# Sinusoidal-feature running memory followed by a top-two mixture of experts

A Trainium2 kernel in raw Bass, and a series of changes to it. Each change is traced through the code, then its result is given.

The kernel runs in phases: `setup`, `memory`, and `mixture`, where the last projects, routes tokens to experts, runs the routed experts and finishes with a normalisation. Each phase opens its own on-chip buffers and semaphores in an `ExitStack` and gives each engine it uses its own instruction stream. In `routed`, GpSimd gathers `ROWS` tokens per tile, the tensor engine runs `turn`, `up` and `down`, the scalar engine runs `high`, `rectified` and `squared`, and the vector engine supplies weights, low parts and the output copy. Gather, weight and output buffers have `U` = 4 slots, while `xs`, `px`, `ph`, `rel`, `hid` and `po` have two, chosen by `u % 2`. Counting semaphores order the engines: a consumer waits for the producer's count for its tile, and a producer waits for the count that shows the slot's former tile has been consumed.

## The inputs

The reference program's inputs, by name, type and shape:

~~~text
L0_attn_x: float32 [4, 1024, 128]
L0_attn_W_in: float32 [128, 416]
L0_attn_conv_k: float32 [4, 1, 160]
L0_attn_theta: float32 [1, 1, 32, 4, 8]
L0_attn_decay_slopes: float32 [28]
L0_attn_anchor_slopes: float32 [4]
L0_attn_score_scale: float32 [32]
L0_attn_W_re: float32 [4, 4]
L0_attn_W_im: float32 [4, 4]
L0_attn_norm_scale: float32 [8]
L0_attn_W_out: float32 [128, 128]
L0_ffn_router_w: float32 [8, 128]
L0_ffn_w_fc: float32 [8, 512, 128]
L0_ffn_w_proj: float32 [8, 128, 512]
L0_ffn_shared_fc: float32 [512, 128]
L0_ffn_shared_proj: float32 [128, 512]
~~~

## The kernel

This version passes the check below. Parts that the changes do not touch are left out, as marked.

~~~python
from contextlib import ExitStack
import concourse.bass as bass
from concourse import mybir
ALU = mybir.AluOpType
ACT = mybir.ActivationFunctionType
AX = mybir.AxisListType
F32 = mybir.dt.float32
F32R = mybir.dt.float32r
I32 = mybir.dt.int32
U32 = mybir.dt.uint32
P = 128
D = 128
B, L = 4, 1024
TPB = L // P
NT = B * TPB
K, H, M, KQ = 32, 4, 8, 4
REP = K // KQ
KH = K * H
HM = H * M
NF = KH * M
TAPS = 4
HALO = TAPS - 1
E, FF = 8, 512
FC = FF // P
NE = E + 1
GT = 4
NG = NT // GT
NTOK = B * L
ROWS = 128
TILES = (2 * NTOK + E * (ROWS - 1)) // ROWS
SLOTS = TILES * ROWS // P
ROUND = 12582912.0
TURN = 6.283185
HALF_PI = 1.5707963267948966
EPS = 1e-5
def build(nc, x, W_in, conv_k, theta, decay_slopes, anchor_slopes, score_scale, W_re, W_im,
          norm_scale, W_out, router_w, w_fc, w_proj, shared_fc, shared_proj, tables, out):
    ctx = ExitStack()
    def sb(name, shape, dt=F32, c=ctx):
        return c.enter_context(nc.sbuf_tensor(name, shape, dt))
    def ps(name, shape, c):
        return c.enter_context(nc.psum_tensor(name, shape, F32))
    with ctx:
        x_tok = sb("x_tok", [P, NT + 1, D])
        xT = sb("xT", [P, 2, B, HALO + L + P], F32R)
        y_all = sb("y_all", [P, NT, KH])
        p_tok = sb("p_tok", [P, TPB, B, K])
        inv_den = sb("inv_den", [P, TPB, B, K])
        ident = sb("ident", [P, P])
        tri = sb("tri", [P, P])
        wconv = sb("wconv", [P, 2, TAPS, KH], F32R)
        wq = sb("wq", [P, 2, 2 * KQ * HM], F32R)
        thblk = sb("thblk", [P, 2, NF], F32R)
        w_out = sb("w_out", [P, D])
        routerT = sb("routerT", [P, E])
        half_pi = sb("half_pi", [P, 1])
        rows = sb("rows", [P, P + NT])
        x1_dram = nc.dram_tensor("x1_scratch", (NTOK, D), F32, kind="Internal").ap()
        pick_dram = nc.dram_tensor("pick_scratch", (2 * NTOK, D), F32, kind="Internal").ap()
        setup(nc, x, W_in, conv_k, theta, decay_slopes, anchor_slopes, score_scale, W_re, W_im,
              norm_scale, W_out, router_w, tables, x_tok, xT, p_tok, inv_den, ident, tri, wconv, wq,
              thblk, w_out, routerT, half_pi, rows)
        memory(nc, xT, y_all, p_tok, inv_den, tri, wconv, wq, thblk, half_pi)
        mixture(nc, x_tok, y_all, ident, tri, rows, w_out, routerT, w_fc, w_proj, shared_fc, shared_proj,
                x1_dram, pick_dram, out)
def setup(nc, x, W_in, conv_k, theta, decay_slopes, anchor_slopes, score_scale, W_re, W_im,
          norm_scale, W_out, router_w, tables, x_tok, xT, p_tok, inv_den, ident, tri, wconv, wq,
          thblk, w_out, routerT, half_pi, rows):
    with ExitStack() as c:
        def sb(name, shape, dt=F32):
            return c.enter_context(nc.sbuf_tensor("setup_" + name, shape, dt))
        def ps(name, shape):
            return c.enter_context(nc.psum_tensor("setup_" + name, shape, F32))
        def sem(name):
            return c.enter_context(nc.semaphore("setup_" + name))
        TOTAL = KH + K + 2 * KQ * HM
# ... lines 77 to 127 left out
        N_SMALL = 3 * B + B + 2 + 2 + 3
# ... lines 129 to 215 left out
            def link(ins):
                n[0] += 1
                ins.then_inc(dchain, 1)
                dve.wait_ge(dchain, n[0])
# ... lines 220 to 308 left out
def memory(nc, xT, y_all, p_tok, inv_den, tri, wconv, wq, thblk, half_pi):
    with ExitStack() as c:
        def sb(name, shape, dt=F32):
            return c.enter_context(nc.sbuf_tensor("memory_" + name, shape, dt))
        def ps(name, shape):
            return c.enter_context(nc.psum_tensor("memory_" + name, shape, F32))
        def sem(name):
            return c.enter_context(nc.semaphore("memory_" + name))
# ... lines 317 to 326 left out
        last_rows = sb("last_rows", [P, B, 2 * NF])
        ph = ps("ph", [P, NF])
        nsum = ps("nsum", [P, 2 * NF])
        pk = ps("pk", [P, P])
# ... lines 331 to 351 left out
        def steps(eng, front, body):
            front()
            body(0, True, False)
            with eng.Fori(1, TPB - 1) as step:
                body(step, False, False)
            body(TPB - 1, False, True)
        def ahead(step, b, n):
            return (step, b + n) if b + n < B else (step + 1, b + n - B)
        @block.tensor
        def _(pe):
# ... lines 362 to 373 left out
            def phases(step, b, lead=False):
# ... lines 375 to 384 left out
                for h in range(2):
                    for n, (a, w) in enumerate(((0, 0), (1, 0), (0, 1))):
                        last = nc.tensor.matmul(ph[:, h * 512:(h + 1) * 512], k_st[:, s, a, :],
                                                thblk[:, w, h * 512:(h + 1) * 512], start=(n == 0), stop=(n == 2))
                last.then_inc(ph_done, 1)
            def sums(step, b, first):
# ... lines 391 to 394 left out
                for h in range(2):
                    if not (first and b == 0):
                        pe.wait_ge(prod_done, 2 * i - 1 + h)
                        pe.wait_ge(rows_kept, 2 * i - 1 + h)
# ... lines 399 to 403 left out
            def front():
                for b in range(3):
                    values(0, b, True)
                    if b < 2:
                        phases(0, b, True)
            def body(step, first, last):
                for b in range(B):
                    if not (last and b + 2 >= B):
                        phases(*ahead(step, b, 2))
                    if not (last and b + 3 >= B):
                        values(*ahead(step, b, 3))
                    sums(step, b, first)
            steps(pe, front, body)
        @block.scalar
        def _(act):
            def k_part(step, b, lead=False):
                i, s = B * step + b, b % 2
                act.wait_ge(k_done, i + 1)
                if not lead or b >= 2:
                    act.wait_ge(ph_done, i - 1)
                nc.scalar.copy(k_st[:, s, 0, :], pk[:]).then_inc(k_high, 1)
            def rounding(step, b, lead=False):
                i, s = B * step + b, b % 2
                act.wait_ge(ph_done, i + 1)
                if not lead:
                    act.wait_ge(frac_done, i - 1)
                nc.scalar.activation(rounded[:, s, :], ph[:], ACT.Copy, bias=ROUND).then_inc(rnd_done, 1)
                act.wait_ge(q_done, i + 1)
                if not (lead or isinstance(step, int) and step == 0):
                    act.wait_ge(prod_done, 2 * i - 6)
                nc.scalar.copy(query[:, b, :], pq[:]).then_inc(q_kept, 1)
            def sine(step, b, lead=False):
                i, s = B * step + b, b % 2
                act.wait_ge(frac_done, i + 1)
                nc.scalar.activation(afrac[:, s, :], frac[:, s, :], ACT.Abs).then_inc(abs_done, 1)
                if not lead:
                    act.wait_ge(wfeat_done, i - 1)
                nc.scalar.activation(feat[:, s, 0, :], frac[:, s, :], ACT.Sin, scale=TURN)
            def cosine(step, b):
                i, s = B * step + b, b % 2
                act.wait_ge(abs_done, i + 1)
                nc.scalar.activation(feat[:, s, 1, :], afrac[:, s, :], ACT.Sin, scale=-TURN,
                                     bias=half_pi[:]).then_inc(feat_done, 1)
            def rows(step, b, h, first):
                i = B * step + b
                if not first:
                    act.wait_ge(carried[b], 16 * step)
                act.wait_ge(prod_done, 2 * i + 1 + h)
                nc.scalar.copy(last_rows[96:P, b, h * NF:(h + 1) * NF], nsum[96:P, h * NF:(h + 1) * NF]
                               ).then_inc(rows_kept, 1)
            def front():
                for b in range(3):
                    k_part(0, b, True)
                    if b < 2:
                        rounding(0, b, True)
                        sine(0, b, True)
                        cosine(0, b)
            def body(step, first, last):
                for b in range(B):
                    if not (last and b + 2 >= B):
                        rounding(*ahead(step, b, 2))
                    if not (last and b + 3 >= B):
                        k_part(*ahead(step, b, 3))
                    if not (last and b + 2 >= B):
                        sine(*ahead(step, b, 2))
                    rows(step, b, 0, first)
                    if not (last and b + 2 >= B):
                        cosine(*ahead(step, b, 2))
                    rows(step, b, 1, first)
            steps(act, front, body)
        @block.vector
        def _(dve):
            def x_part(step, b, lead=False):
                i, s = B * step + b, b % 2
                if not lead or b >= 2:
                    dve.wait_ge(q_done, i - 1)
                nc.vector.tensor_copy(x_st[:, s], xT[:, :, b, bass.ds(step * P + HALO, P)].bitcast(F32)
                                      ).then_inc(x_ready, 1)
            def k_part(step, b, lead=False):
                i, s = B * step + b, b % 2
                dve.wait_ge(k_high, i + 1)
                nc.vector.tensor_tensor(k_st[:, s, 1, :], pk[:], k_st[:, s, 0, :].bitcast(F32), ALU.subtract
                                        ).then_inc(k_low, 1)
            def fraction(step, b, lead=False):
                i, s = B * step + b, b % 2
                dve.wait_ge(rnd_done, i + 1)
                if not lead:
                    dve.wait_ge(feat_done, i - 1)
                nc.vector.scalar_tensor_tensor(frac[:, s, :], rounded[:, s, :], -ROUND, ph[:],
                                               ALU.add, ALU.subtract).then_inc(frac_done, 1)
            def read_out(step, b, first):
                i, s = B * step + b, b % 2
                dve.wait_ge(q_kept, i + 1)
                if not (first and b == 0):
                    dve.wait_ge(red_done, i)
                for h in range(2):
# ... lines 500 to 505 left out
                dve.wait_ge(prod_done, 2 * i + 2)
                if not (first and b == 0):
                    dve.wait_ge(y_done, i)
                nc.vector.tensor_reduce(y_raw[:], prod[:].rearrange("p h (c m) -> p c h m", m=M), AX.XY, ALU.add
# ... lines 510 to 516 left out
            def front():
                for b in range(3):
                    x_part(0, b, True)
                    k_part(0, b, True)
                    if b < 2:
                        fraction(0, b, True)
            def body(step, first, last):
                for b in range(B):
                    if not (last and b + 2 >= B):
                        fraction(*ahead(step, b, 2))
                    if not (last and b + 3 >= B):
# ... lines 528 to 555 left out
def mixture(nc, x_tok, y_all, ident, tri, rows, w_out, routerT, w_fc, w_proj, shared_fc, shared_proj,
            x1_dram, pick_dram, out):
    with ExitStack() as ctx:
        w1 = ctx.enter_context(nc.sbuf_tensor("w1", [P, 2, NE, FF], F32R))
        w2 = ctx.enter_context(nc.sbuf_tensor("w2", [P, NE, FC, D], F32))
        logits = ctx.enter_context(nc.sbuf_tensor("logits", [P, NT, E], F32))
        weight = ctx.enter_context(nc.sbuf_tensor("weight", [P, 2, NT], F32))
        take = ctx.enter_context(nc.sbuf_tensor("take", [P, SLOTS + ROWS // P], U32))
        put = ctx.enter_context(nc.sbuf_tensor("put", [P, SLOTS], U32))
        expert = ctx.enter_context(nc.sbuf_tensor("expert", [1, TILES], I32))
# ... lines 566 to 570 left out
def project(nc, x_tok, y_all, ident, w_out, routerT, w_fc, w_proj, shared_fc, shared_proj, w1, w2,
            logits, x1_dram):
    with ExitStack() as c:
        def sb(name, shape, dt=F32):
            return c.enter_context(nc.sbuf_tensor("project_" + name, shape, dt))
        def ps(name, shape):
            return c.enter_context(nc.psum_tensor("project_" + name, shape, F32))
        def sem(name):
            return c.enter_context(nc.semaphore("project_" + name))
# ... lines 580 to 590 left out
        xs = sb("xs", [P, 2, 2, GT * P], F32R)
        rel = sb("rel", [P, FC, GT * P])
        hid = sb("hid", [P, FC, GT * P])
        pw = [ps(f"pw{m}", [P, 512]) for m in range(2)]
        pa = ps("pa", [P, 512])
# ... lines 596 to 619 left out
        log_kept = sem("log_kept")
        up_done = sem("up_done")
        rel_done = sem("rel_done")
        hid_done = sem("hid_done")
        hid_act = sem("hid_act")
        down_done = sem("down_done")
        acc_done = sem("acc_done")
        stored = [sem(f"stored{i}") for i in range(2)]
# ... lines 628 to 639 left out
            def load(n, s, fc, pj):
                sp.dma_start(w_nat[:, s, 0], fc.rearrange("(c p) d -> p c d", p=P)).then_inc(w_in[s], 16)
                sp.dma_start(w_nat[:, s, 1].rearrange("p c d -> p (c d)"), pj).then_inc(w_in[s], 16)
            def front():
                load(0, 1, shared_fc, shared_proj)
                load(1, 0, w_fc[0], w_proj[0])
# ... lines 646 to 657 left out
        def _(pe):
            def turn(n, s, arrived, first=False):
                pe.wait_ge(w_in[s], arrived)
                for m in range(2):
                    if not first:
                        if m == 0:
                            pe.wait_ge(w_low, n)
                        else:
                            pe.wait_ge(w_kept, 2 * n)
                    for q in range(FC):
                        last = nc.tensor.transpose(pw[m][:, q * P:(q + 1) * P], w_nat[:, s, m, q, :], ident[:])
                    last.then_inc(turned, 1)
            def turn_y(g):
                pe.wait_ge(sy_ready, g + 1)
                if not (isinstance(g, int) and g == 0):
                    pe.wait_ge(res_done, g)
                for t in range(GT):
                    last = nc.tensor.transpose(pa[:, t * P:(t + 1) * P], sy[:, t * KH:(t + 1) * KH], ident[:])
                last.then_inc(yT_done, 1)
            def proj(g):
                pe.wait_ge(yT_kept, g + 1)
                for t in range(GT):
                    last = nc.tensor.matmul(pa[:, t * D:(t + 1) * D], syT[:, t, :], w_out[:], start=True, stop=True)
                last.then_inc(proj_done, 1)
            def turn_x(g, s):
                pe.wait_ge(xn_done, g + 1)
                for t in range(GT):
                    last = nc.tensor.transpose(pb[:, t * P:(t + 1) * P], xn[:, s, t, :], ident[:])
                last.then_inc(xnT_done, 1)
            def route_x(g):
                pe.wait_ge(xnT_kept, g + 1)
                if not (isinstance(g, int) and g == 0):
                    pe.wait_ge(log_kept, g)
                for t in range(GT):
                    last = nc.tensor.matmul(pl[:, t * E:(t + 1) * E], xnT[:, t, :], routerT[:], start=True, stop=True)
                last.then_inc(log_done, 1)
            def up(g, s, q, first):
                if q == 0:
                    pe.wait_ge(xs_done, g + 1)
                if not (first and q < 2):
                    pe.wait_ge(rel_done, g * FC + q - 1)
                for m, (a, w) in enumerate(((0, 0), (1, 0), (0, 1))):
                    last = nc.tensor.matmul(phid[q % 2][:], w1[:, w, E, q * P:(q + 1) * P], xs[:, s, a, :],
                                            start=(m == 0), stop=(m == 2))
                last.then_inc(up_done, 1)
            def down(g, first):
                pe.wait_ge(hid_done, (g + 1) * (FC - 1))
                pe.wait_ge(hid_act, g + 1)
                if not first:
                    pe.wait_ge(acc_done, g)
                for t in range(GT):
                    for q in range(FC):
                        last = nc.tensor.matmul(pout[:, t * D:(t + 1) * D], hid[:, q, t * P:(t + 1) * P],
                                                w2[:, E, q, :], start=(q == 0), stop=(q == FC - 1))
                last.then_inc(down_done, 1)
            def front():
                turn(0, 1, 32, True)
                turn_y(0)
                proj(0)
                turn_y(1)
                turn_x(0, 0)
                proj(1)
                route_x(0)
            def body(g, s, left):
                for q in range(FC):
                    up(g, s, q, isinstance(g, int) and g == 0)
                if left > 1:
                    turn_y(g + 2)
# ... lines 726 to 730 left out
                if left:
                    route_x(g + 1)
                down(g, isinstance(g, int) and g == 0)
            groups(pe, front, body)
        @block.scalar
        def _(act):
            def keep(n, e):
                act.wait_ge(turned, 2 * n + 1)
                nc.scalar.copy(w1[:, 0, bass.ds(e, 1), :].rearrange("p o f -> p (o f)"), pw[0][:]).then_inc(w_kept, 1)
                act.wait_ge(turned, 2 * n + 2)
                nc.scalar.copy(w2[:, bass.ds(e, 1)].rearrange("p o c d -> p (o c d)"), pw[1][:]).then_inc(w_kept, 1)
            def keep_y(g):
                act.wait_ge(yT_done, g + 1)
                nc.scalar.copy(syT[:].rearrange("p t c -> p (t c)"), pa[:]).then_inc(yT_kept, 1)
            def root(g):
                act.wait_ge(var_done, g + 1)
                nc.scalar.activation(std[:], mv[:, :, 1], ACT.Sqrt, bias=eps[:]).then_inc(std_done, 1)
            def keep_x(g, first):
                act.wait_ge(xnT_done, g + 1)
                if not first:
                    act.wait_ge(log_done, g)
                    act.wait_ge(xs_done, g)
                nc.scalar.copy(xnT[:].rearrange("p t c -> p (t c)"), pb[:]).then_inc(xnT_kept, 1)
            def relu(g, q, first):
                act.wait_ge(up_done, g * FC + q + 1)
                if q == 0 and not first:
                    act.wait_ge(down_done, g)
                nc.scalar.activation(rel[:, q, :], phid[q % 2][:], ACT.Relu).then_inc(rel_done, 1)
            def square(g):
                act.wait_ge(rel_done, g * FC + FC)
                nc.scalar.activation(hid[:, FC - 1, :], rel[:, FC - 1, :], ACT.Square).then_inc(hid_act, 1)
            def silu(n):
                v = y_all[:, n * GT:(n + 1) * GT, :]
                nc.scalar.activation(v, v, ACT.Silu).then_inc(silu_done, 1)
            def front():
                silu(0)
                silu(1)
                keep_y(0)
                for n in range(2, NG):
                    silu(n)
                keep(0, E)
                root(0)
                keep_y(1)
                keep_x(0, True)
                root(1)
            def body(g, s, left):
                for q in range(FC):
                    relu(g, q, isinstance(g, int) and g == 0)
                if left > 1:
                    keep_y(g + 2)
# ... lines 781 to 788 left out
        def _(pool):
            def body(g, s, left):
                for q in range(FC - 1):
                    pool.wait_ge(rel_done, g * FC + q + 1)
                    nc.gpsimd.tensor_tensor(hid[:, q, :], rel[:, q, :], rel[:, q, :], ALU.mult
                                            ).then_inc(hid_done, 1)
            groups(pool, lambda: None, body)
        @block.vector
        def _(dve):
            nc.vector.memset(eps[:], EPS)
            def low(n, e):
                dve.wait_ge(w_kept, 2 * n + 1)
                nc.vector.tensor_tensor(w1[:, 1, bass.ds(e, 1), :].rearrange("p o f -> p (o f)"), pw[0][:],
                                        w1[:, 0, bass.ds(e, 1), :].rearrange("p o f -> p (o f)").bitcast(F32),
                                        ALU.subtract).then_inc(w_low, 1)
            def take_y(g, first):
                if first:
                    dve.wait_ge(silu_done, 1)
                else:
                    dve.wait_ge(silu_done, 2 if isinstance(g, int) and g == 1 else NG)
                    dve.wait_ge(yT_done, g)
                nc.vector.tensor_copy(sy[:], y_all[:, bass.ds(g * GT, GT), :].rearrange("p t c -> p (t c)")
# ... lines 811 to 827 left out
            def invert(g):
                dve.wait_ge(std_done, g + 1)
                nc.vector.reciprocal(rstd[:], std[:]).then_inc(rstd_done, 1)
            def normalise(g, s):
                dve.wait_ge(rstd_done, g + 1)
                if not (isinstance(g, int) and g < 2):
                    dve.wait_ge(stored[s], 8 * (g - s))
                    dve.wait_ge(acc_done, g - 1)
# ... lines 836 to 839 left out
            def split(g, s):
                dve.wait_ge(xnT_kept, g + 1)
                xv = xnT[:].rearrange("p t c -> p (t c)")
                nc.vector.tensor_copy(xs[:, s, 0, :], xv).then_inc(xs_high, 1)
                dve.wait_ge(xs_high, g + 1)
                nc.vector.tensor_tensor(xs[:, s, 1, :], xv, xs[:, s, 0, :].bitcast(F32), ALU.subtract
                                        ).then_inc(xs_done, 1)
            def keep_logits(g):
                dve.wait_ge(log_done, g + 1)
                nc.vector.tensor_copy(logits[:, bass.ds(g * GT, GT), :].rearrange("p t e -> p (t e)"), pl[:]
                                      ).then_inc(log_kept, 1)
            def front():
                take_y(0, True)
                take_y(1, False)
                measure(0, True)
                low(0, E)
                invert(0)
                normalise(0, 0)
                split(0, 0)
                measure(1, False)
                invert(1)
                normalise(1, 1)
                keep_logits(0)
            def body(g, s, left):
# ... lines 864 to 872 left out
                if left > 1:
                    invert(g + 2)
                dve.wait_ge(down_done, g + 1)
                nc.vector.tensor_tensor(y_all[:, bass.ds(g * GT, GT), :].rearrange("p t c -> p (t c)"), pout[:],
                                        xn[:, s].rearrange("p t c -> p (t c)"), ALU.add).then_inc(acc_done, 1)
# ... lines 878 to 880 left out
def route(nc, logits, tri, rows, weight, take, put, expert):
    TP = 8
    TURNS = 2 * NT // TP
    COLS = SLOTS + SLOTS % 2
    MOST = NTOK // ROWS
    with ExitStack() as c:
        def sb(name, shape, dt=F32):
            return c.enter_context(nc.sbuf_tensor("route_" + name, shape, dt))
        def ps(name, shape):
            return c.enter_context(nc.psum_tensor("route_" + name, shape, F32))
        def sem(name):
            return c.enter_context(nc.semaphore("route_" + name))
# ... lines 893 to 932 left out
        def turns(eng, body):
            body(0, 0, True)
            body(1, 1, True)
            with eng.Fori(2, TURNS - 1, 2) as n:
                body(n, 0, False)
                body(n + 1, 1, False)
        @block.scalar
        def _(act):
            act.wait_ge(shifted, 1)
            nc.scalar.activation(prob[:], tmp[:], ACT.Exp).then_inc(exp_done, 1)
        @block.tensor
        def _(pe):
# ... lines 945 to 948 left out
            def body(n, s, first, last):
                pe.wait_ge(hotA, n + 1)
                pe.wait_ge(hotB, n + 1)
                for u in range(TP):
                    end = nc.tensor.matmul(plist[:], oneA[:, s, u, :], oneB[:, s, u, :], start=(first and u == 0),
                                           stop=(last and u == TP - 1))
                end.then_inc(listed, 1)
            body(0, 0, True, False)
# ... lines 957 to 975 left out
        def _(dve):
            cnt = [0]
            def link(ins):
                cnt[0] += 1
                ins.then_inc(chain, 1)
                dve.wait_ge(chain, cnt[0])
            def over_e(v):
                return v.unsqueeze(2).broadcast_to([P, NT, E])
# ... lines 984 to 988 left out
            nc.vector.memset(keep[:, :, 0:1], 0.0)
            nc.vector.tensor_scalar(steps[:], iota[:, 0:MOST], float(ROWS), None, ALU.mult)
            link(nc.vector.tensor_reduce(mx[:, 0], logits[:], AX.X, ALU.max))
            nc.vector.tensor_tensor(tmp[:], logits[:], over_e(mx[:, 0]), ALU.subtract).then_inc(shifted, 1)
# ... lines 993 to 1027 left out
            link(nc.vector.tensor_tensor(total[:], upto[:], total[:], ALU.subtract))
            link(nc.vector.tensor_scalar(tiles[:, 3], tiles[:, 3], float(ROWS), -1.0, ALU.mult, ALU.add))
            link(nc.vector.tensor_tensor(base[:], pr[:].rearrange("p (i e) -> p i e", e=E),
                                         total[:].rearrange("p e i -> p i e"), ALU.add))
# ... lines 1032 to 1042 left out
                    dve.wait_ge(listed, n - 1)
                nc.vector.tensor_tensor(oneA[:, s], iota.unsqueeze(1).broadcast_to([P, TP, P]),
                                        lv[:, bass.ds(n * TP, TP)].unsqueeze(2).broadcast_to([P, TP, P]), ALU.is_equal
                                        ).then_inc(hotA, 1)
                if not first:
                    dve.wait_ge(hotB, n - 1)
                nc.vector.tensor_tensor(oneH[:, s], iota[:, 0:COLS].unsqueeze(1).broadcast_to([P, TP, COLS]),
                                        hv[:, bass.ds(n * TP, TP)].unsqueeze(2).broadcast_to([P, TP, COLS]),
                                        ALU.is_equal).then_inc(hotH, 1)
            turns(dve, body)
            dve.wait_ge(listed, TURNS)
            link(nc.vector.tensor_copy(sl[:, 0], plist[:, 0:SLOTS]))
            link(nc.vector.tensor_scalar(sl[:, 1], sl[:, 0], -1.0, None, ALU.mult))
            link(nc.vector.tensor_tensor(sl[:, 1], sl[:, 1], sl[:, 0], ALU.max))
            link(nc.vector.tensor_scalar(sl[:, 1], sl[:, 1], -1.0, None, ALU.add))
            nc.vector.tensor_scalar(take[:, 0:SLOTS], sl[:, 1], 0.0, None, ALU.max)
            link(nc.vector.tensor_scalar(sl[:, 2], sl[:, 0], 0.0, float(NTOK), ALU.is_lt, ALU.mult))
            link(nc.vector.tensor_tensor(sl[:, 1], sl[:, 1], sl[:, 2], ALU.add))
            link(nc.vector.tensor_scalar(sl[:, 2], sl[:, 0], 0.0, float(4 * NTOK), ALU.is_equal, ALU.mult))
            nc.vector.tensor_tensor(put[:], sl[:, 1], sl[:, 2], ALU.add)
def routed(nc, ident, w1, w2, take, put, expert, x1_dram, pick_dram):
    HALVES = ROWS // P
    U = 4
    with ExitStack() as c:
        def sb(name, shape, dt=F32):
            return c.enter_context(nc.sbuf_tensor("routed_" + name, shape, dt))
        def ps(name, shape):
            return c.enter_context(nc.psum_tensor("routed_" + name, shape, F32))
        def sem(name):
            return c.enter_context(nc.semaphore("routed_" + name))
        take_st = sb("take_st", [P, U, HALVES], U32)
        put_st = sb("put_st", [P, U, HALVES], U32)
        xg = sb("xg", [P, U, HALVES, D])
        xs = sb("xsr", [P, 2, 2, ROWS], F32R)
        w1c = sb("w1c", [P, U, 2, FF], F32R)
        w2c = sb("w2c", [P, U, FC, D])
        rel = sb("relr", [P, 2, FC * ROWS])
        hid = sb("hidr", [P, 2, FC * ROWS])
        ob = sb("ob", [P, U, HALVES, D])
        px = [ps(f"px{i}", [P, ROWS]) for i in range(2)]
        ph = [ps(f"phr{i}", [P, FC * ROWS]) for i in range(2)]
        po = [ps(f"por{i}", [P, HALVES * D]) for i in range(2)]
        take_ready = sem("take_ready")
        put_ready = sem("put_ready")
        gather_due = sem("gather_due")
        scatter_due = sem("scatter_due")
        gathered = [sem(f"gathered{u}") for u in range(U)]
        scattered = [sem(f"scattered{u}") for u in range(U)]
        turned = sem("x_turned_r")
        x_high = sem("x_high_r")
        x_low = sem("x_low_r")
        w_ready = sem("w_ready")
        up_done = sem("up_done_r")
        rel_done = sem("rel_done_r")
        hid_done = sem("hid_done_r")
        down_done = sem("down_done_r")
        kept = sem("kept")
        block = c.enter_context(nc.Block())
        LAST = TILES // U * U if TILES % U else TILES - U
        def tiles(eng, front, body):
            front()
            for u in range(U):
                body(u, u)
            with eng.Fori(U, LAST - U + 1, U) as t:
                for u in range(U):
                    body(t + u, u)
            for u in range(TILES - LAST):
                body(LAST + u, u)
        def beyond(t, n):
            return isinstance(t, int) and t + n >= TILES
        def early(t, n):
            return isinstance(t, int) and t < n
        def passes(t, u):
            return (16 * HALVES // U) * (t - u) + 16 * HALVES
        @block.gpsimd
        def _(pool):
            def gather(t, u):
                pool.wait_ge(take_ready, t + 1)
                if not early(t, U):
                    pool.wait_ge(turned, t - U + 1)
                pool.sem_inc(gather_due, 1)
                for h in range(HALVES):
                    nc.gpsimd.indirect_dma_start(
                        out=xg[:, u, h, :], out_offset=None, in_=x1_dram,
                        in_offset=bass.IndirectOffsetOnAxis(ap=take_st[:, u, h:h + 1], axis=0)
                    ).then_inc(gathered[u], 16)
            def front():
                for t in range(U):
                    gather(t, t)
            def body(t, u):
                if not beyond(t, U):
                    gather(t + U, u)
                pool.wait_ge(kept, t + 1)
                pool.wait_ge(put_ready, t + 1)
                pool.sem_inc(scatter_due, 1)
                for h in range(HALVES):
                    nc.gpsimd.indirect_dma_start(
                        out=pick_dram, in_=ob[:, u, h, :], in_offset=None,
                        out_offset=bass.IndirectOffsetOnAxis(ap=put_st[:, u, h:h + 1], axis=0),
                        bounds_check=2 * NTOK - 1, oob_is_err=False).then_inc(scattered[u], 16)
            tiles(pool, front, body)
            for u in range(U):
                pool.wait_ge(scattered[u], 16 * HALVES * len(range(u, TILES, U)))
        @block.tensor
        def _(pe):
            def turn(t, u):
                pe.wait_ge(gathered[u], passes(t, u))
                if not early(t, 2):
                    pe.wait_ge(x_low, t - 1)
                for h in range(HALVES):
                    last = nc.tensor.transpose(px[u % 2][:, h * P:(h + 1) * P], xg[:, u, h, :], ident[:])
                last.then_inc(turned, 1)
            def up(t, u):
                s = u % 2
                pe.wait_ge(x_low, t + 1)
                pe.wait_ge(w_ready, t + 1)
                if not early(t, 2):
                    pe.wait_ge(rel_done, t - 1)
                for q in range(FC):
                    for m, (a, w) in enumerate(((0, 0), (1, 0), (0, 1))):
                        last = nc.tensor.matmul(ph[s][:, q * ROWS:(q + 1) * ROWS], w1c[:, u, w, q * P:(q + 1) * P],
                                                xs[:, s, a, :], start=(m == 0), stop=(m == 2))
                last.then_inc(up_done, 1)
            def down(t, u):
                s = u % 2
                pe.wait_ge(hid_done, t + 1)
                if not early(t, 2):
                    pe.wait_ge(kept, t - 1)
                for h in range(HALVES):
                    for q in range(FC):
                        last = nc.tensor.matmul(po[s][:, h * D:(h + 1) * D],
                                                hid[:, s, q * ROWS + h * P:q * ROWS + (h + 1) * P],
                                                w2c[:, u, q, :], start=(q == 0), stop=(q == FC - 1))
                last.then_inc(down_done, 1)
            def front():
                turn(0, 0)
                turn(1, 1)
                up(0, 0)
            def body(t, u):
                if not beyond(t, 1):
                    up(t + 1, (u + 1) % U)
                if not beyond(t, 2):
                    turn(t + 2, (u + 2) % U)
                down(t, u)
            tiles(pe, front, body)
        @block.scalar
        def _(act):
            def high(t, u):
                act.wait_ge(turned, t + 1)
                if not early(t, 2):
                    act.wait_ge(up_done, t - 1)
                nc.scalar.copy(xs[:, u % 2, 0, :], px[u % 2][:]).then_inc(x_high, 1)
            def rectified(t, u):
                act.wait_ge(up_done, t + 1)
                if not early(t, 2):
                    act.wait_ge(hid_done, t - 1)
                nc.scalar.activation(rel[:, u % 2, :], ph[u % 2][:], ACT.Relu).then_inc(rel_done, 1)
            def squared(t, u):
                act.wait_ge(rel_done, t + 1)
                if not early(t, 2):
                    act.wait_ge(down_done, t - 1)
                nc.scalar.activation(hid[:, u % 2, :], rel[:, u % 2, :], ACT.Square).then_inc(hid_done, 1)
            def front():
                high(0, 0)
                high(1, 1)
                rectified(0, 0)
                squared(0, 0)
            def body(t, u):
                if not beyond(t, 1):
                    rectified(t + 1, (u + 1) % U)
                if not beyond(t, 2):
                    high(t + 2, (u + 2) % U)
                if not beyond(t, 1):
                    squared(t + 1, (u + 1) % U)
            tiles(act, front, body)
        @block.vector
        def _(dve):
            def take_part(t, u):
                if not early(t, U):
                    dve.wait_ge(gathered[u], passes(t - U, u))
                nc.vector.tensor_copy(take_st[:, u, :], take[:, bass.ds(t * HALVES, HALVES)]).then_inc(take_ready, 1)
            def put_part(t, u):
                if not early(t, U):
                    dve.wait_ge(scattered[u], passes(t - U, u))
                nc.vector.tensor_copy(put_st[:, u, :], put[:, bass.ds(t * HALVES, HALVES)]).then_inc(put_ready, 1)
            def weights(t, u):
                e = dve.value_load(expert[0:1, bass.ds(t, 1)], min_val=0, max_val=E - 1)
                if not early(t, U):
                    dve.wait_ge(down_done, t - U + 1)
                nc.vector.tensor_copy(w1c[:, u], w1[:, :, bass.ds(e, 1), :].rearrange("p a o f -> p a (o f)").bitcast(F32))
                nc.vector.tensor_copy(w2c[:, u], w2[:, bass.ds(e, 1)].rearrange("p o c d -> p (o c) d")
                                      ).then_inc(w_ready, 1)
            def low(t, u):
                dve.wait_ge(x_high, t + 1)
                nc.vector.tensor_tensor(xs[:, u % 2, 1, :], px[u % 2][:], xs[:, u % 2, 0, :].bitcast(F32), ALU.subtract
                                        ).then_inc(x_low, 1)
            def front():
                for t in range(4):
                    take_part(t, t)
                put_part(0, 0)
                for t in range(2):
                    weights(t, t)
                    low(t, t)
                weights(2, 2)
            def body(t, u):
# ... lines 1248 to 1251 left out
                if not beyond(t, 2):
                    low(t + 2, (u + 2) % U)
                dve.wait_ge(down_done, t + 1)
                if not early(t, U):
                    dve.wait_ge(scattered[u], passes(t - U, u))
                nc.vector.tensor_copy(ob[:, u].rearrange("p h d -> p (h d)"), po[u % 2][:]).then_inc(kept, 1)
# ... lines 1258 to 1260 left out
def finish(nc, y_all, weight, pick_dram, out):
    with ExitStack() as c:
        def sb(name, shape, dt=F32):
            return c.enter_context(nc.sbuf_tensor("finish_" + name, shape, dt))
        def sem(name):
            return c.enter_context(nc.semaphore("finish_" + name))
# ... lines 1267 to 1292 left out
        def groups(eng, front, body):
# ... lines 1294 to 1300 left out
            body(NG - 1, 1)
        def early(g, n):
            return isinstance(g, int) and g < n
        @block.sync
        def _(sp):
            ov = out.rearrange("b (j p) d -> (b j) p d", p=P)
            def load(g, s):
                if not early(g, 2):
                    sp.wait_ge(one_scaled, g - 1)
                    sp.wait_ge(two_done, g - 1)
# ... lines 1311 to 1313 left out
            def store(g, s):
                sp.wait_ge(xo_done, g + 1)
                sp.wait_ge(xo_part, g + 1)
                sp.dma_start(ov[bass.ds(g * GT, GT)].rearrange("j p d -> p j d"), xo[:, s]).then_inc(stored[s], 16)
# ... lines 1318 to 1329 left out
        def _(pool):
            def body(g, s):
                pool.wait_ge(picked[s], 16 * (g - s) + 32)
                if not early(g, 2):
                    pool.wait_ge(res_done, g - 1)
                wv = weight[:, 0, bass.ds(g * GT, GT)].unsqueeze(2).broadcast_to([P, GT, D])
# ... lines 1336 to 1341 left out
        def _(act):
            def second(g, s):
                act.wait_ge(picked[s], 16 * (g - s) + 32)
                if not early(g, 2):
                    act.wait_ge(res_done, g - 1)
                for t in range(GT):
                    last = nc.scalar.mul(two[:, s, t, :], pick[:, s, 1, t, :], weight[:, 1, bass.ds(g * GT + t, 1)])
                last.then_inc(two_done, 1)
            def root(g, s):
                act.wait_ge(var_done, g + 1)
                nc.scalar.activation(std[:, s], mv[:, s, :, 1], ACT.Sqrt, bias=eps[:]).then_inc(std_done, 1)
            def normalise(g, s):
                act.wait_ge(shift_done, g + 1)
                if not early(g, 2):
                    act.wait_ge(stored[s], 8 * (g - s))
                for t in range(GT - 1):
# ... lines 1358 to 1360 left out
            def front():
                act.wait_ge(eps_set, 1)
                second(0, 0)
                second(1, 1)
            def body(g, s):
                root(g, s)
                if not (isinstance(g, int) and g >= NG - 2):
                    second(g + 2, s)
                normalise(g, s)
            groups(act, front, body)
        @block.vector
        def _(dve):
            nc.vector.memset(eps[:], EPS).then_inc(eps_set, 1)
            def add(g, s):
                dve.wait_ge(one_done, g + 1)
                dve.wait_ge(two_done, g + 1)
                if not early(g, 2):
                    dve.wait_ge(xo_done, g - 1)
                    dve.wait_ge(xo_part, g - 1)
# ... lines 1380 to 1390 left out
            def invert(g, s):
# ... lines 1392 to 1394 left out
                nc.vector.scalar_tensor_tensor(shift[:, s], mv[:, s, :, 0], -1.0, rstd[:, s], ALU.mult, ALU.mult
                                               ).then_inc(shift_done, 1)
                if not early(g, 2):
                    dve.wait_ge(stored[s], 8 * (g - s))
                t = GT - 1
                nc.vector.tensor_scalar(xo[:, s, t, :], res[:, s, t, :], mv[:, s, t, 0:1], rstd[:, s, t:t + 1],
                                        ALU.subtract, ALU.mult).then_inc(xo_part, 1)
            def front():
                add(0, 0)
                measure(0, 0)
            def body(g, s):
                more = not (isinstance(g, int) and g == NG - 1)
                if more:
                    add(g + 1, 1 - s)
# ... lines 1409 to 1412 left out
INS = ["L0_attn_x", "L0_attn_W_in", "L0_attn_conv_k", "L0_attn_theta", "L0_attn_decay_slopes",
# ... lines 1414 to 1416 left out
def kernel(**inputs):
# ... lines 1418 to 1431 left out
    args = [nc.dram_tensor(n, a.shape, mb.dt.float32, kind="ExternalInput").ap() for n, a in arrays.items()]
    out = nc.dram_tensor("out", (B, L, D), mb.dt.float32, kind="ExternalOutput").ap()
# ... lines 1434 to 1437 left out
~~~

## The check

Each version is built for the chip and then run in the instruction-level simulator with its race detector on. The run must end, and the outputs must be finite and agree with the reference within bounds. A version can fail by a data race (a PSUM bank conflict among them), a semaphore race, a deadlock, NaN or inf, wrong values, a read of memory that it has not written, or a refusal by the build. The simulator fills memory that was never written with NaN and refuses most reads of bytes that still belong to an earlier tile.

## Change 1, to the kernel above

~~~diff
--- before.py
+++ after.py
@@ -26,7 +26,7 @@
 GT = 4
 NG = NT // GT
 NTOK = B * L
-ROWS = 128
+ROWS = 256
 TILES = (2 * NTOK + E * (ROWS - 1)) // ROWS
 SLOTS = TILES * ROWS // P
 ROUND = 12582912.0
@@ -1076,7 +1076,7 @@
         xs = sb("xsr", [P, 2, 2, ROWS], F32R)
         w1c = sb("w1c", [P, U, 2, FF], F32R)
         w2c = sb("w2c", [P, U, FC, D])
-        rel = sb("relr", [P, 2, FC * ROWS])
+        rel = sb("relr", [P, 2, 2 * ROWS])
         hid = sb("hidr", [P, 2, FC * ROWS])
         ob = sb("ob", [P, U, HALVES, D])
         px = [ps(f"px{i}", [P, ROWS]) for i in range(2)]
@@ -1162,10 +1162,11 @@
                     for m, (a, w) in enumerate(((0, 0), (1, 0), (0, 1))):
                         last = nc.tensor.matmul(ph[s][:, q * ROWS:(q + 1) * ROWS], w1c[:, u, w, q * P:(q + 1) * P],
                                                 xs[:, s, a, :], start=(m == 0), stop=(m == 2))
-                last.then_inc(up_done, 1)
+                    if q % 2:
+                        last.then_inc(up_done, 1)
             def down(t, u):
                 s = u % 2
-                pe.wait_ge(hid_done, t + 1)
+                pe.wait_ge(hid_done, 2 * t + 2)
                 if not early(t, 2):
                     pe.wait_ge(kept, t - 1)
                 for h in range(HALVES):
@@ -1190,18 +1191,24 @@
             def high(t, u):
                 act.wait_ge(turned, t + 1)
                 if not early(t, 2):
-                    act.wait_ge(up_done, t - 1)
+                    act.wait_ge(up_done, 2 * (t - 2) + 2)
                 nc.scalar.copy(xs[:, u % 2, 0, :], px[u % 2][:]).then_inc(x_high, 1)
             def rectified(t, u):
-                act.wait_ge(up_done, t + 1)
-                if not early(t, 2):
-                    act.wait_ge(hid_done, t - 1)
-                nc.scalar.activation(rel[:, u % 2, :], ph[u % 2][:], ACT.Relu).then_inc(rel_done, 1)
+                s = u % 2
+                for h in range(2):
+                    o = h * 2 * ROWS
+                    act.wait_ge(up_done, 2 * t + h + 1)
+                    if not early(t, 1):
+                        act.wait_ge(hid_done, 2 * t + h - 1)
+                    nc.scalar.activation(rel[:, h, :], ph[s][:, o:o + 2 * ROWS], ACT.Relu).then_inc(rel_done, 1)
             def squared(t, u):
-                act.wait_ge(rel_done, t + 1)
-                if not early(t, 2):
-                    act.wait_ge(down_done, t - 1)
-                nc.scalar.activation(hid[:, u % 2, :], rel[:, u % 2, :], ACT.Square).then_inc(hid_done, 1)
+                s = u % 2
+                for h in range(2):
+                    o = h * 2 * ROWS
+                    act.wait_ge(rel_done, 2 * t + h + 1)
+                    if h == 0 and not early(t, 2):
+                        act.wait_ge(down_done, t - 1)
+                    nc.scalar.activation(hid[:, s, o:o + 2 * ROWS], rel[:, h, :], ACT.Square).then_inc(hid_done, 1)
             def front():
                 high(0, 0)
                 high(1, 1)
~~~

The change sets `ROWS` to 256, re-slots `rel` by half-tile, and has `up`, `rectified` and `squared` signal twice per tile. Two things are to be checked: whether both Relu reads of `ph[s]` for tile t-2 are finished before `up` at tile t overwrites it behind its `rel_done` wait of `t - 1`, and whether each `rel[:, h, :]` has been squared for tile t-1 before `rectified` refills it.

`rel_done` rises twice per tile, so the two Relu reads of tile t-2 end at count 2t-2. The wait `pe.wait_ge(rel_done, t - 1)` asks for less: 1 of 2 when t is 2. The tensor engine's own stream supplies the rest. `body` issues `up(t + 1, ...)`, then `turn`, then `down(t, u)`, so `up` for tile t stands behind `down` for tile t-2, which waits for `hid_done` at 2(t-2)+2. Each Square waits for `rel_done` at `2 * t + h + 1`, the Relu of its own half. Once `down(0)` passes at 2, both reads of `ph[0]` are finished, and only then can `up(2)` write it. The early `up_done` lets the Relu of h=0 run beside the matmuls of q=2 and q=3; with `ROWS` 256 each half of `ph[s]` is 512 fp32 columns, the size of one PSUM bank, so the two use different banks.

The Square of half h of tile t-1 is `hid_done` increment 2(t-1)+h+1 = 2t+h-1, the exact count `rectified` awaits before writing `rel[:, h, :]`. The Trainium skill, page "PSUM — Partial Sum Buffer", states that ScalarE's queue is strict FIFO, so the count names that Square. `squared` for tile t-1 is queued ahead of `rectified` for tile t, so the wait needs nothing behind itself.

Verdict: it passes the check.

Result: the version passed the check.

## Change 2, on top of change 1

~~~diff
--- before.py
+++ after.py
@@ -1156,9 +1156,9 @@
                 s = u % 2
                 pe.wait_ge(x_low, t + 1)
                 pe.wait_ge(w_ready, t + 1)
-                if not early(t, 2):
-                    pe.wait_ge(rel_done, t - 1)
                 for q in range(FC):
+                    if q % 2 == 0 and not early(t, 2):
+                        pe.wait_ge(rel_done, 2 * (t - 2) + q // 2 + 1)
                     for m, (a, w) in enumerate(((0, 0), (1, 0), (0, 1))):
                         last = nc.tensor.matmul(ph[s][:, q * ROWS:(q + 1) * ROWS], w1c[:, u, w, q * P:(q + 1) * P],
                                                 xs[:, s, a, :], start=(m == 0), stop=(m == 2))
~~~

The change replaces the single `rel_done` wait at the head of `up` with one wait before each pair of chunks, at `2 * (t - 2) + q // 2 + 1`. Two things are to be checked: whether that count is reached only after `rectified` has read the matching half of `ph[s]` for tile t-2, and whether every increment it needs can arrive without work that the tensor engine issues after the wait.

`rectified` raises `rel_done` once per half, so half h of tile t-2 is increment 2(t-2)+h+1. The new waits run at q=0 and q=2, where `q // 2` is 0 and 1, giving 2(t-2)+1 and 2(t-2)+2. With `ROWS` 256, q=0 and q=1 write columns 0:512, the range that h=0 reads as `o:o + 2 * ROWS`; q=2 and q=3 write 512:1024, the range of h=1. The Trainium skill, page "PSUM — Partial Sum Buffer", gives ScalarE a strict FIFO queue, so each count covers the Relu of the half about to be overwritten. For t=2 the counts are 1 and 2, both from tile 0.

On the tensor engine, `up` for tile t is issued after `down` for tile t-2, which waits for `hid_done` at 2(t-2)+2. Every Square behind that count had first waited for its own Relu's `rel_done`. Both increments have therefore already arrived when the new waits are reached. The Relus themselves needed `up_done` only through 2(t-2)+2, raised by `up` for tile t-2, two tiles earlier. No increment depends on later tensor work.

Verdict: it passes the check.

Result: the version passed the check.

## Change 3, on top of change 2

~~~diff
--- before.py
+++ after.py
@@ -26,7 +26,7 @@
 GT = 4
 NG = NT // GT
 NTOK = B * L
-ROWS = 256
+ROWS = 128
 TILES = (2 * NTOK + E * (ROWS - 1)) // ROWS
 SLOTS = TILES * ROWS // P
 ROUND = 12582912.0
~~~

The change sets `ROWS` back to 128 and keeps the half-tile handshakes among `up`, `rectified`, `squared` and `down`. Two things are to be checked: whether the tensor engine's writes to one half of `ph[s]` and the Relu's read of the other half are kept safe where both halves share a PSUM bank, and whether the slices `o:o + 2 * ROWS` and the two `rel` slots still cover all `FC` chunks.

With `ROWS` 128, `ph[s]` is 512 fp32 columns, 2048 bytes per partition, which is the size of one bank. Each half, `o:o + 2 * ROWS`, is 256 columns or 1024 bytes, so both halves lie in that bank. `up(0, 0)` raises `up_done` to 1 after q=1 and then issues six more matmuls into columns 256:512 for q=2 and q=3. `rectified(0, 0)` with h=0 waits for `up_done` at 1 and reads columns 0:256 on partitions 0 to 127. Nothing orders that read against the six matmuls; the scalar engine first waits for count 2 at the h=1 Relu, behind this read. The Trainium skill, page "PSUM — Partial Sum Buffer", says two engines on one bank and quadrant collide even on disjoint columns, and that the hardware does not arbitrate. The handshake by halves separates bytes but not banks.

The slices cover everything: `o` is 0 and 256, and `rel` is two slots of 256, together the 512 columns of the four chunks. `squared` writes the same two ranges of `hid[:, s]`. Coverage holds, so the unordered bank access on `ph[0]` decides: a PSUM conflict at tile 0.

Verdict: it fails with a data race.

Result: the version failed with a data race.

~~~text
PsumBankConflict: PSUM bank conflict (core 0): Activation READ(routed_phr0) and the earlier PE WRITE(routed_phr0) both use PSUM bank 2, partitions 0-31, and nothing orders them: the earlier instruction is PE instruction #1373 and engine Activation is only synchronized with PE instructions through #1367. Two engines may not access one 2048-byte PSUM bank within the same 32-partition quadrant at the same time, reads included and whether or not their bytes overlap (here partitions 0-127 on PE and 0-127 on Activation): the bank is one single-ported RAM per partition and the hardware does not arbitrate. On trn2 the NEFF runs to completion and NRT reports TRAINIUM_NC_ERROR_TYPE_PSUM_COLLISION (NRT_EXEC_COMPLETED_WITH_ERR, code 1004), a colliding read can return corrupted data and a colliding Activation or DVE write is mostly dropped; measured for every pairing of a PE write, an Activation read or write and a DVE read or write in one block, clean across quadrants and across banks. Order the two with a semaphore wait, or put them on different banks. (neuron-cc's scheduler fences such pairs, in a pass concourse does not run; Tile serializes the accesses to each PSUM bank.)
[cut]
~~~

## Change 4, to the kernel above

~~~diff
--- before.py
+++ after.py
@@ -1156,9 +1156,9 @@
                 s = u % 2
                 pe.wait_ge(x_low, t + 1)
                 pe.wait_ge(w_ready, t + 1)
-                if not early(t, 2):
-                    pe.wait_ge(rel_done, t - 1)
                 for q in range(FC):
+                    if q % 2 == 0 and not early(t, 2):
+                        pe.wait_ge(rel_done, 2 * (t - 2) + q // 2 + 1)
                     for m, (a, w) in enumerate(((0, 0), (1, 0), (0, 1))):
                         last = nc.tensor.matmul(ph[s][:, q * ROWS:(q + 1) * ROWS], w1c[:, u, w, q * P:(q + 1) * P],
                                                 xs[:, s, a, :], start=(m == 0), stop=(m == 2))
~~~

The change replaces the `rel_done` wait of `t - 1` in `up` with a wait before each pair of chunks, at `2 * (t - 2) + q // 2 + 1`. Two things are to be checked: whether `rectified`, as printed, can raise `rel_done` to that count before `up` at tile t completes, and whether reaching the count means that the matching half of `ph[s]` has been read for tile t-2.

`rectified` as printed handles the whole of `ph[u % 2][:]` in one Relu and raises `rel_done` once per tile; `up` raises `up_done` once, after its last chunk. At t=2 the new waits ask for 1 and 2, the Relus of tiles 0 and 1, which wait for `up(0)` and `up(1)`. At t=3 they ask for 3 and 4. Count 3 is the Relu of tile 2, whose `up` is finished. Count 4 is the Relu of tile 3. That Relu waits for `up_done` at 4, and the fourth increment sits on the last matmul of `up(3)`, in q=3. The tensor engine is stopped before q=2 of that same `up(3)`. The circle closes: `up(3)` needs `rectified(3)`, and `rectified(3)` needs `up(3)`.

Reaching the count would be enough for the data. The Relu of tile t-2 is increment t-1, and 2(t-2)+1 is at least t-1 for every t from 2 on, so `ph[s]` would have been read. The overwrite is safe, but at t=3 it stops half-way; `down(2)`, and the output copy and the scatter of tile 2, starve behind it.

Verdict: it deadlocks.

Result: the version deadlocked.

~~~text
DeadlockException: Deadlock detected!
simulate(): machine quiescent with 21 timeline(s) still parked — deadlock:
  core 0 I-3326: parked on SemWait { wait: SyncWait { sync_type: semaphore, id: 207, ant_name: Some("routed_kept"), wait_mode: sem_ge_imm, wait_value: Some(3), wait_reg: None }, receive_overhead_ns: 8 }
  core 0 I-3511: parked on DeviceAcquire { device: Engine { engine: PE, component: WAIT_STAGE }, role: OTHER, parts: DeviceParts { mask: 65535, mode: 0 } }
  core 0 I-3511: parked on SemWait { wait: SyncWait { sync_type: semaphore, id: 204, ant_name: Some("routed_rel_done_r"), wait_mode: sem_ge_imm, wait_value: Some(4), wait_reg: None }, receive_overhead_ns: 29 }
  core 0 I-3512: parked on DeviceAcquire { device: Engine { engine: PE, component: WAIT_STAGE }, role: OTHER, parts: DeviceParts { mask: 65535, mode: 0 } }
[cut]
~~~

## Change 5, on top of change 1

~~~diff
--- before.py
+++ after.py
@@ -1162,11 +1162,10 @@
                     for m, (a, w) in enumerate(((0, 0), (1, 0), (0, 1))):
                         last = nc.tensor.matmul(ph[s][:, q * ROWS:(q + 1) * ROWS], w1c[:, u, w, q * P:(q + 1) * P],
                                                 xs[:, s, a, :], start=(m == 0), stop=(m == 2))
-                    if q % 2:
-                        last.then_inc(up_done, 1)
+                last.then_inc(up_done, 1)
             def down(t, u):
                 s = u % 2
-                pe.wait_ge(hid_done, 2 * t + 2)
+                pe.wait_ge(hid_done, t + 1)
                 if not early(t, 2):
                     pe.wait_ge(kept, t - 1)
                 for h in range(HALVES):
~~~

The change makes `up` increment `up_done` once per tile, after the last chunk, and makes `down` wait for `hid_done` at `t + 1`. Two things are to be checked: whether `up_done` can reach the `2 * t + h + 1` that `rectified` awaits before later tiles need the scalar engine, and whether `hid_done` at `t + 1` means that both halves of `hid[:, s]` are written for tile t.

`up_done` now rises once per tile, while `rectified` awaits `2 * t + h + 1`. Tile 0 asks for 1 and 2, which `up(0)` and `up(1)` supply; `up(1)` precedes `down(0)` on the tensor engine. Tile 1 asks for 3, hence `up(2)`. That needs `x_low` at 3, from `low(2)`, which needs `x_high` at 3, from `high(2)`. The scalar `body` queues `high(2)` behind `rectified(1)`, so this circle would stop the kernel. It is not met first: on the tensor engine `up(2)` stands behind `down(0)`.

`squared` raises `hid_done` twice per tile. For tile 0, count 1 follows the Square into columns 0:512 of `hid[:, 0]`, and count 2 follows the Square into 512:1024. `down(0)` waits for `t + 1` = 1. Its q=0 and q=1 matmuls read the first range, but q=2 reads from `q * ROWS` = 512, the range the h=1 Square writes. No wait on the tensor engine ahead of that read covers count 2, so that read is unordered against the write: a data race on `hid` at tile 0.

Verdict: it fails with a data race.

Result: the version failed with a data race.

~~~text
RaceCondition: Single-core race (core 0)
READ(routed_hidr) without proper synchronization with prior op WRITE(routed_hidr) which is Activation instruction #389, but this READ is only synchronized with Activation instructions through #388.
Prior Instruction I-3859 : ACT Activation wait:S[routed_rel_done_r]>=2 out=[dt.float32@routed_hidr_set+512:[[2048, 128], [1, 512]]] in=[dt.float32@routed_relr_set+512:[[1024, 128], [1, 512]], 0, 1, 0] func=ActivationFunctionType.Square  update:S[routed_hid_done_r]++1
Current Instruction I-3547 :  PE Matmult out=[dt.float32@routed_por0_set:[[256, 128], [1, 128]]] in=[dt.float32@routed_w2c_set+256:[[2048, 128], [1, 128]], dt.float32@routed_hidr_set+512:[[2048, 128], [1, 128]]] start_tensor_calc=False stop_tensor_calc=False tile_size=(128, 128) tile_position=(0, 0) 
~~~

## Change 6, on top of change 2

~~~diff
--- before.py
+++ after.py
@@ -1162,11 +1162,10 @@
                     for m, (a, w) in enumerate(((0, 0), (1, 0), (0, 1))):
                         last = nc.tensor.matmul(ph[s][:, q * ROWS:(q + 1) * ROWS], w1c[:, u, w, q * P:(q + 1) * P],
                                                 xs[:, s, a, :], start=(m == 0), stop=(m == 2))
-                    if q % 2:
-                        last.then_inc(up_done, 1)
+                last.then_inc(up_done, 1)
             def down(t, u):
                 s = u % 2
-                pe.wait_ge(hid_done, 2 * t + 2)
+                pe.wait_ge(hid_done, t + 1)
                 if not early(t, 2):
                     pe.wait_ge(kept, t - 1)
                 for h in range(HALVES):
~~~

The change moves the `up_done` increment to the end of `up`, once per tile, and lowers the `hid_done` wait in `down` to `t + 1`; the per-half `rel_done` waits stay. Two things are to be checked: whether `down` reads `hid[:, s]` only after both Square halves of tile t, and whether the `up_done` waits in `rectified` and the `rel_done` waits in `up` can all be met without a cycle.

`squared` writes `hid[:, s]` in two instructions, `o` = 0 and `o` = 512, each raising `hid_done` by 1. For tile 0, count 1 covers columns 0:512 only. `down(0)` waits for `t + 1` = 1 and then runs q from 0 to 3, reading `q * ROWS + h * P`: q=2 starts at column 512 and q=3 at 768. Both belong to the h=1 Square, whose count is 2, and the tensor engine waits for no such count before reading. The matmul read and the Square write of the second half are unordered, a data race on `hid`.

`rectified(0)` needs `up_done` at 1 and 2, given by `up(0)` and `up(1)`; both skip the `rel_done` waits through `early(t, 2)`, so tile 0 does reach its Squares. `rectified(1)` needs 3, from `up(2)`. That waits for `x_low` at 3, thus `low(2)`, thus `high(2)`, which is queued behind `rectified(1)` on the scalar engine. This circle is a second fault. `up(2)` is issued after `down(0)`, so the race at tile 0 comes first.

Verdict: it fails with a data race.

Result: the version failed with a data race.

~~~text
RaceCondition: Single-core race (core 0)
READ(routed_hidr) without proper synchronization with prior op WRITE(routed_hidr) which is Activation instruction #389, but this READ is only synchronized with Activation instructions through #388.
Prior Instruction I-3892 : ACT Activation wait:S[routed_rel_done_r]>=2 out=[dt.float32@routed_hidr_set+512:[[2048, 128], [1, 512]]] in=[dt.float32@routed_relr_set+512:[[1024, 128], [1, 512]], 0, 1, 0] func=ActivationFunctionType.Square  update:S[routed_hid_done_r]++1
Current Instruction I-3547 :  PE Matmult out=[dt.float32@routed_por0_set:[[256, 128], [1, 128]]] in=[dt.float32@routed_w2c_set+256:[[2048, 128], [1, 128]], dt.float32@routed_hidr_set+512:[[2048, 128], [1, 128]]] start_tensor_calc=False stop_tensor_calc=False tile_size=(128, 128) tile_position=(0, 0) 
~~~
